# A change to a kernel

A Trainium2 kernel in Tile for eight cores. Each change is traced through the code before it is run; then its result is given, and at the end why.

## The inputs

The reference program's inputs, by name, type and shape, before any split over the cores:

~~~text
x: bfloat16 [8, 2048, 64]
adj: bfloat16 [2048, 2048]
L0_gnn_H: bfloat16 [2048, 64]
L0_gnn_W: bfloat16 [64, 64]
L0_gnn_W_ind: bfloat16 [64, 64]
L0_gnn_a_node: bfloat16 [64]
L0_gnn_a_gn: bfloat16 [64]
L0_gnn_a_ge: bfloat16 [64]
L0_gnn_fcW: bfloat16 [64, 128]
L0_gnn_fcb: bfloat16 [128]
L0_gnn_av: bfloat16 [128]
L1_gnn_W: bfloat16 [64, 64]
L1_gnn_a: bfloat16 [128, 1]
L2_gnn_intervention_value: bfloat16 [1, 64]
L2_gnn_W1: bfloat16 [64, 128]
L2_gnn_b1: bfloat16 [64]
L2_gnn_W2: bfloat16 [64, 64]
L2_gnn_b2: bfloat16 [64]
L3_gnn_embedding: bfloat16 [2048, 16]
L3_gnn_weight: bfloat16 [16, 3, 64, 64]
L3_gnn_bias: bfloat16 [16, 64]
~~~

## The kernel

This version passes the check below. Parts that the changes do not touch are left out, as marked.

~~~python
import contextlib
import numpy as np
import ml_dtypes
import concourse.tile as tile
from concourse import mybir
F32 = mybir.dt.float32
BF = mybir.dt.bfloat16
I16 = mybir.dt.int16
I32 = mybir.dt.int32
A = mybir.AluOpType
AF = mybir.ActivationFunctionType
AX = mybir.AxisListType
GROUP = [list(range(8))]
def input_shard_spec():
    return {"x": (("core_a", "core_b", "hbm"), None, None)}
def tpos(s):
    return (s % 2) * 8 + s // 2
def spos(t):
    return (t % 8) * 2 + t // 8
def col(ap):
    return ap.unsqueeze(1)
def bcast(ap, n):
    return ap.unsqueeze(2).to_broadcast([ap.shape[0], ap.shape[1], n])
def flat(ap):
    return ap.rearrange("p a b -> p (a b)")
def kernel(tc, ins, outs):
    nc = tc.nc
    V, S, P, T = nc.vector, nc.scalar, nc.gpsimd, nc.tensor
# ... lines 29 to 42 left out
    with contextlib.ExitStack() as ctx:
        M = ctx.enter_context(tc.sbuf_pool(name="main", bufs=1))
        def mt(shape, dt, name):
            return M.tile(list(shape), dt, name=name)
# ... lines 47 to 77 left out
        scr = [nc.dram_tensor(f"fb_scratch{i}", [4096], F32, kind="Internal") for i in range(4)]
        ABC = mt([128, 2, 128], BF, "ABC")
        FC = mt([128, 2, 128], BF, "FC")
        W1g = mt([64, 64], BF, "W1g")
        WS = mt([128, 3, 8, 64], BF, "WS")
        W1B = mt([128, 2, 2, 64], BF, "W1B")
        W2B = mt([128, 2, 64], BF, "W2B")
        MB = mt([128, 2, 64], BF, "MB")
        U2B = mt([128, 2, 64], BF, "U2B")
        c2b = mt([128, 64], F32, "c2b")
        BB = mt([128, 8, 64], BF, "BB")
        emb = mt([128, 16, 16], BF, "emb")
        embP = nc.dram_tensor("emb_by_dim", [16, 2, 8, 128], BF, kind="Internal")
# ... lines 91 to 94 left out
        b2b = mt([128, 64], BF, "b2b")
        one_c = mt([128, 1], F32, "one_c")
        mone_c = mt([128, 1], F32, "mone_c")
        warm = mt([128, 1], F32, "warm")
        V.memset(one_c[:], 1.0)
        P.memset(onec[:], 1.0)
        P.memset(chk[:], 1.0)
# ... lines 102 to 112 left out
        G_ = nc.gpsimd
# ... lines 114 to 141 left out
        SA = ctx.enter_context(tc.sbuf_pool(name="sharea", bufs=1))
        maskA = SA.tile([128, 8, 2048], BF, name="maskA", offset=0)
        EP = SA.tile([128, 8, 2048], BF, name="EP", offset=0)
        SH = ctx.enter_context(tc.sbuf_pool(name="share", bufs=1))
        CSt = [SH.tile([128, 4, 512], BF, name=f"CS{q}", offset=4096 * q) for q in range(4)]
        ONTt = [SH.tile([128, 16, 128], BF, name=f"ONT{q}", offset=16384 + 4096 * q) for q in range(4)]
        maskB = [SH.tile([128, 2048], BF, name=f"maskB{q}", offset=4096 * q) for q in range(8)]
        def mask(s):
            return maskA[:, s, :] if s < 8 else maskB[s - 8][:]
        def emit_mask(s):
            V.tensor_scalar(mask(s), adjT[:, tpos(s), :], 0.5, None, A.is_gt)
        xa = mt([128, 16, 64], F32, "xa")
        hin = mt([128, 16, 64], BF, "hin")
        LNP = ctx.enter_context(tc.sbuf_pool(name="lnp", bufs=1))
        def layernorm(xs, c, E=V):
            st = LNP.tile([128, 8, 6], F32, name="ln_st")
            ms = LNP.tile([128, 8], F32, name="ln_ms")
            d = LNP.tile([128, 8], F32, name="ln_d")
            m2 = LNP.tile([128, 8], F32, name="ln_m2")
            nm = LNP.tile([128, 8], F32, name="ln_nm")
            yi = LNP.tile([128, 8], I32, name="ln_y")
            xc = LNP.tile([128, 8, 64], F32, name="ln_xc")
# ... lines 164 to 179 left out
            for s in range(8):
                if s < 4:
                    E.tensor_scalar(xc[:, s, :], xs[:, b + s, :], nm[:, s:s + 1], 0.0, A.add, A.max)
                else:
                    S.activation(xc[:, s, :], xs[:, b + s, :], AF.Relu, bias=nm[:, s:s + 1])
            E.tensor_tensor(hin[:, b:b + 8, :], xc[:], bcast(y, 64), A.mult)
        def effects(ep, v, c, lo, hi, fresh=True):
            for s in range(lo, hi):
                for h in range(2):
                    T.matmul(ep[64 * h:64 * h + 64, :], v[:, s, :], adjT[:, tpos(s), 1024 * h + 512 * c:1024 * h + 512 * c + 512], start=(fresh and s == 0), stop=(s == 15), skip_group_check=not fresh)
        def within(dst, src):
            S.activation(dst, src, AF.Square)
        def transpose_hin(PS, dst, c, eng=None):
            tp = PS.tile([128, 8, 128], BF, name="tr")
            for q in range(4 * c, 4 * c + 4):
                T.transpose(tp[:, q, :], flat(hin[:, 2 * q:2 * q + 2, :]), ident)
            cs = slice(4 * c, 4 * c + 4)
            (V.tensor_copy if c and eng is None else S.copy)(dst[:, cs, :], tp[:, cs, :])
        with contextlib.ExitStack() as l0:
            L = l0.enter_context(tc.sbuf_pool(name="l0", bufs=1))
            LW = l0.enter_context(tc.sbuf_pool(name="l0w", bufs=3))
            PS = l0.enter_context(tc.psum_pool(name="ps0", bufs=1))
            def p_small(shape, dt=F32):
                return PS.tile(shape, dt, name="sm")
            def p_big():
                return PS.tile([128, 1024], F32, name="dp", bufs=2)
            nz = PS.tile([128, 512], F32, name="nz")
# ... lines 207 to 209 left out
            wt = L.tile([64, 2, 64], BF, name="wt")
            for d in range(2):
                S.copy(wt[:, d, :], wtp[:])
            fp = p_small([128, 2])
            T.matmul(fp[:], flat(wt[:]), vecs[0:64, 0:2], start=True, stop=True)
            for h in range(2):
                hp = slice(64 * h, 64 * h + 64)
                S.copy(BD0[hp, h, 64:66], fp[hp, 0:2])
            layernorm(x0s, 1)
            hT = L.tile([128, 8, 128], BF, name="hT")
            HN = L.tile([128, 16, 64], BF, name="HN")
            GN = L.tile([128, 16], BF, name="GN")
            HH = L.tile([128, 16, 64], BF, name="HH")
            GD = L.tile([128, 2, 16], BF, name="GD")
            WH = L.tile([128, 16, 65], BF, name="WH")
            XI = L.tile([128, 16, 65], BF, name="XI")
            sraw = L.tile([128, 16], F32, name="sraw")
            wnode = L.tile([128, 16], F32, name="wnode")
            PAIR = L.tile([128, 16, 2, 64], BF, name="PAIR")
            V.memset(XI[:, :, 64], 1.0)
            for u in range(4):
# ... lines 231 to 237 left out
                o4 = lambda ap: ap.rearrange("p (i s) c -> p i s c", s=2)
                S.copy(o4(HN[:, ss, :]), pv[:, :, :, 0:64])
                V.tensor_copy(GN[:, ss].rearrange("p (i s) -> p i s", s=2), pv[:, :, :, 64])
                V.tensor_copy(sraw[:, ss].rearrange("p (i s) -> p i s", s=2), pv[:, :, :, 65])
                S.copy(o4(XI[:, ss, 0:64]), pv[:, :, :, 66:130])
            V.scalar_tensor_tensor(sraw[:], sraw[:], 0.2, sraw[:], A.mult, A.max)
            within(chk[:, 0:16], sraw[:])
            S.activation(wnode[:], sraw[:], AF.Exp)
            V.tensor_tensor(WH[:, :, 0:64], HN[:], bcast(wnode[:], 64), A.mult)
            V.tensor_copy(WH[:, :, 64], wnode[:])
            Hm = L.tile([128, 16, 64], BF, name="Hm")
            OE = L.tile([128, 8, 512], BF, name="OE")
            cum = L.tile([128, 16, 64], BF, name="cum")
            Rk = L.tile([128, 16, 64], BF, name="Rk")
            cnt = L.tile([128, 16], BF, name="cnt")
            st0 = L.tile([128, 16], F32, name="st0")
            Rd = L.tile([128, 16, 64], BF, name="Rd")
# ... lines 255 to 262 left out
            tot = L.tile([128, 16], F32, name="tot")
# ... lines 264 to 267 left out
            rdp = PS.tile([128, 1024], F32, name="dp", bufs=2)
            for c in range(2):
                T.matmul(rdp[:, 512 * c:512 * c + 512], dif, flat(Rk[:, 8 * c:8 * c + 8, :]), start=True, stop=False)
                T.matmul(rdp[:, 512 * c:512 * c + 512], shf, bcast(cnt[:, 8 * c:8 * c + 8], 64), start=False, stop=True)
            S.copy(flat(Rd[:]), rdp[:])
            vts = {}
            def started(q):
                for s in (2 * q, 2 * q + 1):
                    V.tensor_scalar(CSt[s // 4][:, s % 4, :], iota_p, st0[:, s:s + 1], None, A.is_ge)
            def one_hot_nodes(q):
                for s in (2 * q, 2 * q + 1):
                    onp = PS.tile([128, 512], F32, name="tr")
                    for k in range(4):
                        kb = slice(128 * k, 128 * k + 128)
                        T.matmul(onp[:, kb], CSt[s // 4][:, s % 4, kb], bdif, start=True, stop=True)
                    S.copy(flat(ONTt[s // 4][:, 4 * (s % 4):4 * (s % 4) + 4, :]), onp[:])
            def one_hot_edges(q):
                oep = PS.tile([128, 512], F32, name="oe")
                for h in range(2):
                    s = 2 * q + h
                    T.matmul(oep[64 * h:64 * h + 64, :], Rd[:, s, :], CSt[s // 4][:, s % 4, :], start=True, stop=True)
                V.tensor_tensor(OE[:, q, :], oep[:], iota_pm, A.is_equal)
            HL = Rk
# ... lines 291 to 299 left out
            T.matmul(gdp[:], dif, GN[:], start=True, stop=True)
            S.copy(flat(HH[:]), hdp[:])
            V.tensor_copy(GD[:, 0], gdp[:])
            V.tensor_tensor(flat(HL[:]), hdp[:], flat(HH[:]), A.subtract)
# ... lines 304 to 309 left out
            rden = L.tile([128, 1], F32, name="rden")
            agg = L.tile([128, 64], F32, name="agg")
            ah = L.tile([128, 128], BF, name="ah")
            mn = L.tile([128, 64], F32, name="mn0")
# ... lines 314 to 318 left out
            S.activation(mn[:], mn[:], AF.Exp)
            V.scalar_tensor_tensor(ah[:, 64:128], mn[:], -1.0, agg[:], A.add, A.max)
            tp2 = p_small([128, 64], BF)
            T.transpose(tp2[:], ah[0:64, :], ident[0:64, 0:64])
            ahT = L.tile([128, 2, 64], BF, name="ahT")
            for d in range(2):
                V.tensor_copy(ahT[:, d, :], tp2[:])
            fcb = L.tile([128, 1], F32, name="fcb")
# ... lines 327 to 330 left out
            th = L.tile([128, 128], BF, name="th0")
# ... lines 332 to 335 left out
            RE = L.tile([128, 2, 128], BF, name="RE")
            RS = L.tile([128, 2, 2], BF, name="RS")
# ... lines 338 to 348 left out
            rg = L.tile([128, 16], F32, name="rg")
            def pairs(u):
                zp = (PS.tile([128, 512], F32, name="tr")[:, 0:16] if u >= 6 else nz[:, 64 + 16 * u:80 + 16 * u]).rearrange("p (j c) -> p j c", c=2)
# ... lines 352 to 363 left out
                beta = LW.tile([128, 8], F32, name="beta")
                ese = LW.tile([128, 8], BF, name="ese")
                S.activation(beta[:], zp[:, :, 0], AF.Tanh, scale=0.5)
                V.tensor_scalar(beta[:], beta[:], 0.5, 0.5, A.mult, A.add)
                V.tensor_copy(ese[:], zp[:, :, 1])
                qa = LW.tile([128, 8, 64], BF, name="qa")
                S.activation(qa[:], dp[:, :, 64:128], AF.Identity, bias=one_c[:])
                t1 = LW.tile([128, 8, 64], BF, name="t1")
                V.tensor_tensor(t1[:], dp[:, :, 0:64], bcast(beta[:], 64), A.mult)
                (V if u >= 6 else P).tensor_tensor(qa[:], qa[:], t1[:], A.add)
                V.tensor_scalar(t1[:], qa[:], 1.0, None, A.min)
                S.activation(t1[:], t1[:], AF.Exp, bias=mone_c[:])
                V.tensor_tensor(qa[:], qa[:], t1[:], A.max)
                Vt = LW.tile([128, 8, 65], BF, name="Vt")
                P.tensor_copy(Vt[:, :, 64], ese[:])
                (V if u >= 6 else P).tensor_tensor(Vt[:, :, 0:64], qa[:], bcast(ese[:], 64), A.mult)
                vts[u] = Vt
            def node_sums(u):
                gp = nz[:, 192 + 130 * (u % 2):322 + 130 * (u % 2)].rearrange("p (s c) -> p s c", c=65)
                for si in range(2):
                    s = 2 * u + si
                    for k in range(4):
                        T.matmul(gp[:, si, :], ONTt[s // 4][:, 4 * (s % 4) + k, :], vts[u][:, 4 * si + k, :], start=(k == 0), stop=(k == 3))
                gs = slice(2 * u, 2 * u + 2)
                V.reciprocal(rg[:, gs], gp[:, :, 64])
                for si in range(2):
                    s = 2 * u + si
                    S.activation(PAIR[:, s, 1, :], gp[:, si, 0:64], AF.Identity, bias=mone_c[:], scale=rg[:, s:s + 1])
            eT2 = mt([128, 2, 128], BF, "eT2")
            II = mt([128, 64], BF, "II")
            b1a = mt([128, 1], F32, "b1a")
            b1b = mt([128, 1], F32, "b1b")
            rd = L.tile([128, 16], F32, name="rd")
            cg = L.tile([128, 16], F32, name="cg")
# ... lines 398 to 400 left out
            def industry(g):
                ip = p_small([128, 4, 65])
                for si in range(4):
                    t = tpos(4 * g + si)
                    for k in range(16):
                        T.matmul(ip[:, si, :], adjT[:, k, t * 128:t * 128 + 128], XI[:, spos(k), :], start=(k == 0), stop=(k == 15))
                gs = slice(4 * g, 4 * g + 4)
                V.tensor_scalar(rd[:, gs], ip[:, :, 64], 1.0, None, A.max)
                V.reciprocal(rd[:, gs], rd[:, gs])
                V.tensor_tensor(PAIR[:, gs, 0, :], ip[:, :, 0:64], bcast(rd[:, gs], 64), A.mult)
                P.tensor_tensor(xi[:, gs, :], PAIR[:, gs, 0, :], x0s[:, gs, :], A.add)
            def attn_a(g):
                gs = slice(4 * g, 4 * g + 4)
                P.tensor_tensor(df[:, gs, :], PAIR[:, gs, 1, :], PAIR[:, gs, 0, :], A.subtract)
                tpp = PS.tile([128, 8, 128], BF, name="tr")
                for si in range(4):
                    T.transpose(tpp[:, si, :], PAIR[:, 4 * g + si].rearrange("p k f -> p (k f)"), ident)
                PT = LW.tile([128, 512], BF, name="PT", bufs=1)
                S.copy(PT[:].rearrange("p (s n) -> p s n", n=128), tpp[:, 0:4, :])
                pst[g] = PT
            def attn_b(g):
                PT = pst[g]
                thp = LW.tile([128, 2, 512], BF, name="thp", bufs=1)
                for k2 in range(2):
                    upp = PS.tile([128, 512], F32, name="sm" if k2 and g > 1 else "oe")
                    T.matmul(upp[:], FC[:, k2, :], PT[:], start=True, stop=True)
                    S.activation(thp[:, k2, :], upp[:], AF.Tanh, bias=fcb[:])
                pst[g] = thp
            def attn_c(g):
                thp = pst[g]
                gs = slice(4 * g, 4 * g + 4)
                dps = nz[:, 460:464]
                for si in range(4):
                    T.matmul(dps[:, si:si + 1], thp[:, 1, 128 * si:128 * si + 128], vecs[:, 3:4], start=True, stop=False)
                    T.matmul(dps[:, si:si + 1], thp[:, 0, 128 * si:128 * si + 128], vecs[:, 4:5], start=False, stop=True)
                S.activation(cg[:, gs], dps, AF.Tanh, scale=0.5)
                V.tensor_scalar(cg[:, gs], cg[:, gs], 0.5, 0.5, A.mult, A.add)
                for s in range(4 * g, 4 * g + 4):
                    V.scalar_tensor_tensor(xa[:, s, :], df[:, s, :], cg[:, s:s + 1], xi[:, s, :], A.mult, A.add)
            def prepare():
                wtp = p_small([64, 64], BF)
                T.transpose(wtp[:], W1g[:], ident[0:64, 0:64])
                wt1 = L.tile([64, 2, 64], BF, name="wt1")
# ... lines 444 to 454 left out
                w1d = L.tile([64, 2, 2, 64], BF, name="w1d")
                w2d = L.tile([64, 2, 64], BF, name="w2d")
# ... lines 457 to 474 left out
                w1vd = L.tile([64, 2, 64], BF, name="w1vd")
# ... lines 476 to 500 left out
                    one_hot_edges(u + 1)
                if 0 <= u + 2 < 8:
                    one_hot_nodes(u + 2)
                if 0 <= u < 8:
                    pairs(u)
                if u in (3, 4, 6, 8):
                    industry((3, 4, 6, 8).index(u))
                if 2 <= u < 10:
                    node_sums(u - 2)
                for g, v in enumerate((5, 6, 8, 9)):
                    if u == v:
                        attn_a(g)
                    if u == v + 1:
                        attn_b(g)
                    if u == v + 2:
                        attn_c(g)
                        if g % 2 == 1:
                            layernorm(xa, g // 2)
                for _ in range(2 if u < 5 else 1):
                    next(prep, None)
            for _ in prep:
                pass
            for s in range(16):
                emit_mask(s)
        def safe_path(L1, LW, PS, op):
            hTf = SH.tile([128, 8, 128], BF, name="f_hT", offset=16384)
            HF = SH.tile([128, 16, 64], F32, name="f_h", offset=18432)
            CF = SH.tile([128, 16, 64], F32, name="f_c", offset=22528)
            BT = SH.tile([128, 16, 64], F32, name="f_b", offset=26624)
            sm = L1.tile([128, 16, 4], F32, name="f_sm")
            rows = L1.tile([128, 128], F32, name="f_rows")
            xi1 = L1.tile([128, 16, 65], BF, name="f_xi")
            gf = L1.tile([128, 64], F32, name="f_g")
            fcbf = L1.tile([128, 1], F32, name="f_fcb")
            col1 = L1.tile([128, 8], F32, name="f_col")
            pr = L1.tile([128, 2, 64], BF, name="f_pr")
            df = L1.tile([128, 64], F32, name="f_df")
            ah = L1.tile([64, 128], BF, name="f_ah")
            agg = L1.tile([64, 64], F32, name="f_agg")
            mn = L1.tile([64, 64], F32, name="f_mn")
            ahT = L1.tile([128, 64], BF, name="f_ahT")
            th = L1.tile([128, 2, 128], BF, name="f_th")
            PT = L1.tile([128, 128], BF, name="f_PT")
            row1 = L1.tile([1, 128], F32, name="f_row1")
            def big():
                return LW.tile([128, 2048], BF, name="f_big", bufs=3)
            if True:
                def f32_ps(shape):
                    return PS.tile(shape, F32, name="hp2", bufs=2)
                def bf_ps(shape):
                    return PS.tile(shape, BF, name="tr")
                Hm, al = big(), big()
                hb = LW.tile([128, 1024], BF, name="pt", bufs=6)
                r3 = lambda t: t[:, 0:1024].rearrange("p (s e) -> p s e", e=64)
                P.tensor_scalar(r3(Hm), Hb[:].rearrange("p q h e -> p (q h) e"), 0.0, None, A.is_gt)
                for c in range(2):
                    layernorm(x0s, c, P)
                    transpose_hin(PS, hTf, c, S)
                P.tensor_copy(fcbf[:], vecs[:, 7:8])
                P.memset(xi1[:], 1.0)
                for q in range(8):
                    pp = f32_ps([128, 260])
                    T.matmul(pp[:], hTf[:, q, :], flat(BD0[:]), start=True, stop=True)
                    pv = pp[:].rearrange("p (s c) -> p s c", c=130)
                    qs = slice(2 * q, 2 * q + 2)
                    S.copy(HF[:, qs, :], pv[:, :, 0:64])
                    S.copy(sm[:, qs, 0:2], pv[:, :, 64:66])
                    S.copy(xi1[:, qs, 0:64], pv[:, :, 66:130])
                P.tensor_copy(r3(hb), HF[:])
                P.tensor_copy(col1[:, 0:1], sm[:, 0, 1:2])
                V.scalar_tensor_tensor(sm[:, :, 1], sm[:, :, 1], 0.2, sm[:, :, 1], A.mult, A.max)
                nc.sync.dma_start(scr[0][0:2048].rearrange("(s p) -> p s", p=128), sm[:, :, 1])
                LT = SA.tile([64, 2048], F32, name="f_LT", offset=16384)
                sr = SA.tile([64, 2048], F32, name="f_sr", offset=24576)
                HT = SH.tile([64, 2048], BF, name="f_HT", offset=8192)
                tm = SH.tile([64, 2048], F32, name="f_tm", offset=0)
                nc.sync.dma_start(sr[:], scr[0][0:2048].unsqueeze(0).to_broadcast([64, 2048]))
                for c in range(2):
                    tp = bf_ps([64, 8, 128])
                    for i in range(8):
                        T.transpose(tp[:, i, :], r3(Hm)[:, 8 * c + i, :], ident)
                    S.copy(HT[:, 1024 * c:1024 * c + 1024], flat(tp[:]))
                P.tensor_tensor(LT[:], sr[:], HT[:], A.mult)
                P.tensor_scalar(tm[:], HT[:], -1.0, 1e9, A.add, A.mult)
                P.tensor_tensor(LT[:], LT[:], tm[:], A.add)
                V.tensor_reduce(col1[0:64, 0:1], LT[:], AX.X, A.max)
                P.tensor_scalar(col1[0:64, 1:2], col1[0:64, 0:1], -1.0, None, A.mult)
                S.activation(LT[:], LT[:], AF.Exp, bias=col1[0:64, 1:2])
                V.tensor_reduce(col1[0:64, 2:3], LT[:], AX.X, A.add)
                V.reciprocal(col1[0:64, 3:4], col1[0:64, 2:3])
                P.tensor_scalar(HT[:], LT[:], col1[0:64, 3:4], None, A.mult)
                for c in range(2):
                    tp = bf_ps([128, 8, 64])
                    for i in range(8):
                        s = 8 * c + i
                        T.transpose(tp[:, i, :], HT[:, 128 * s:128 * s + 128], ident[0:64, 0:64])
                    S.copy(al[:, 512 * c:512 * c + 512], flat(tp[:]))
                ap = f32_ps([64, 64])
                for s in range(16):
                    T.matmul(ap[:], r3(al)[:, s, :], r3(hb)[:, s, :], start=(s == 0), stop=(s == 15))
                S.copy(agg[:], ap[:])
                P.tensor_copy(ah[:, 0:64], agg[:])
                P.tensor_scalar(mn[:], agg[:], 0.0, None, A.min)
                S.activation(mn[:], mn[:], AF.Exp)
                V.scalar_tensor_tensor(ah[:, 64:128], mn[:], -1.0, agg[:], A.add, A.max)
                tp = bf_ps([128, 64])
                T.transpose(tp[:], ah[:], ident[0:64, 0:64])
                S.copy(ahT[:], tp[:])
                up = f32_ps([128, 64])
                T.matmul(up[:], FC[:, 1, :], ahT[:], start=True, stop=True)
                S.activation(th[:, 0, 0:64], up[:], AF.Tanh, bias=fcbf[:])
                sp = f32_ps([1, 128])
                T.matmul(sp[:, 0:64], vecs[:, 3:4], th[:, 0, 0:64], start=True, stop=True)
                T.matmul(sp[:, 64:128], vecs[:, 2:3], ahT[:], start=True, stop=True)
                S.copy(row1[:], sp[:])
                nc.sync.dma_start(scr[1][0:128].unsqueeze(0), row1[:])
                nc.sync.dma_start(rows[:], scr[1][0:128].unsqueeze(0).to_broadcast([128, 128]))
                nc.sync.dma_start(scr[2][:].rearrange("(e f) -> e f", f=64), agg[:])
                AG = SA.tile([128, 64, 64], F32, name="f_AG", offset=0)
                nc.sync.dma_start(flat(AG[:]), scr[2][:].unsqueeze(0).to_broadcast([128, 4096]))
                P.tensor_tensor(CF[:], r3(Hm), rows[:, 0:64].unsqueeze(1).to_broadcast([128, 16, 64]), A.mult)
                P.tensor_scalar(BT[:], r3(Hm), -1.0, 1e9, A.add, A.mult)
                P.tensor_tensor(CF[:], CF[:], BT[:], A.add)
                V.tensor_reduce(sm[:, :, 2], CF[:], AX.X, A.max)
                P.tensor_tensor(CF[:], CF[:], bcast(sm[:, :, 2], 64), A.subtract)
                S.activation(CF[:], CF[:], AF.Exp)
                V.tensor_reduce(sm[:, :, 2], CF[:], AX.X, A.add)
                V.reciprocal(sm[:, :, 3], sm[:, :, 2])
                P.tensor_tensor(CF[:], CF[:], bcast(sm[:, :, 3], 64), A.mult)
                P.tensor_tensor(BT[:], rows[:, 64:128].unsqueeze(1).to_broadcast([128, 16, 64]), bcast(sm[:, :, 0], 64), A.add)
                S.activation(BT[:], BT[:], AF.Tanh, scale=0.5)
                P.tensor_scalar(BT[:], BT[:], 0.5, 0.5, A.mult, A.add)
                D = SA.tile([128, 64, 64], F32, name="f_D", offset=16384)
                E = SH.tile([128, 64, 64], F32, name="f_E", offset=0)
                for s in range(16):
                    P.tensor_tensor(D[:], HF[:, s, :].unsqueeze(1).to_broadcast([128, 64, 64]), AG[:], A.subtract)
                    P.tensor_tensor(D[:], D[:], bcast(BT[:, s, :], 64), A.mult)
                    P.tensor_tensor(D[:], D[:], AG[:], A.add)
                    P.tensor_scalar(E[:], D[:], 0.0, None, A.min)
                    S.activation(E[:], E[:], AF.Exp)
                    P.tensor_scalar(D[:], D[:], 0.0, -1.0, A.max, A.add)
                    P.tensor_tensor(D[:], D[:], E[:], A.add)
                    P.tensor_tensor(D[:], D[:], bcast(CF[:, s, :], 64), A.mult)
                    V.tensor_reduce(gf[:], D[:].rearrange("p e f -> p f e"), AX.X, A.add)
                    P.tensor_copy(pr[:, 1, :], gf[:])
                    t = tpos(s)
                    ip = f32_ps([128, 65])
                    for k in range(16):
                        T.matmul(ip[:], adjT[:, k, t * 128:t * 128 + 128], xi1[:, spos(k), :], start=(k == 0), stop=(k == 15))
                    V.tensor_scalar(col1[:, 4:5], ip[:, 64:65], 1.0, None, A.max)
                    V.reciprocal(col1[:, 4:5], col1[:, 4:5])
                    V.tensor_scalar(pr[:, 0, :], ip[:, 0:64], col1[:, 4:5], None, A.mult)
                    tp = bf_ps([128, 128])
                    T.transpose(tp[:], flat(pr[:]), ident)
                    S.copy(PT[:], tp[:])
                    up = f32_ps([128, 2, 128])
                    for k in range(2):
                        T.matmul(up[:, k, :], FC[:, k, :], PT[:], start=True, stop=True)
                    S.activation(th[:], up[:], AF.Tanh, bias=fcbf[:])
                    dps = f32_ps([128, 1])
                    T.matmul(dps[:], th[:, 1, :], vecs[:, 3:4], start=True, stop=False)
                    T.matmul(dps[:], th[:, 0, :], vecs[:, 4:5], start=False, stop=True)
                    S.activation(col1[:, 5:6], dps[:], AF.Tanh, scale=0.5)
                    P.tensor_scalar(col1[:, 5:6], col1[:, 5:6], 0.5, 0.5, A.mult, A.add)
                    P.tensor_tensor(df[:], pr[:, 1, :], pr[:, 0, :], A.subtract)
                    V.scalar_tensor_tensor(df[:], df[:], col1[:, 5:6], pr[:, 0, :], A.mult, A.add)
                    P.tensor_tensor(xa[:, s, :], df[:], x0s[:, s, :], A.add)
                for c in range(2):
                    layernorm(xa, c, P)
                    transpose_hin(PS, hTf, c, S)
                for q in range(8):
                    pp = f32_ps([128, 132])
                    T.matmul(pp[:], hTf[:, q, :], flat(BD1[:]), start=True, stop=True)
                    pv = pp[:].rearrange("p (s c) -> p s c", c=66)
                    qs = slice(2 * q, 2 * q + 2)
                    S.copy(r3(hb)[:, qs, :], pv[:, :, 0:64])
                    S.copy(sm[:, qs, 0:2], pv[:, :, 64:66])
                bh = scr[3][0:2048].rearrange("(h q p) -> h p q", h=2, p=128)
                for h in range(2):
                    nc.sync.dma_start(bh[h], sm[:, h:16:2, 0])
                bB = SA.tile([128, 2048], F32, name="f_bB", offset=0)
                E1 = SA.tile([128, 2048], F32, name="f_E1", offset=8192)
                mk = SA.tile([128, 2048], F32, name="f_mk", offset=16384)
                nc.sync.dma_start(bB[:], scr[3][0:2048].unsqueeze(0).to_broadcast([128, 2048]))
                for t in range(16):
                    s = spos(t)
                    at = Hm
                    nc.sync.dma_start(at[:], ins["adj"][128 * t:128 * t + 128, :])
                    P.tensor_scalar(E1[:], bB[:], sm[:, s, 1:2], None, A.add)
                    V.scalar_tensor_tensor(E1[:], E1[:], 0.2, E1[:], A.mult, A.max)
                    P.tensor_scalar(mk[:], at[:], 0.5, None, A.is_gt)
                    P.tensor_tensor(E1[:], E1[:], mk[:], A.mult)
                    P.tensor_scalar(mk[:], mk[:], -1.0, 9e15, A.add, A.mult)
                    P.tensor_tensor(E1[:], E1[:], mk[:], A.add)
                    V.tensor_reduce(col1[:, 0:1], E1[:], AX.X, A.max)
                    P.tensor_scalar(col1[:, 1:2], col1[:, 0:1], -1.0, None, A.mult)
                    S.activation(E1[:], E1[:], AF.Exp, bias=col1[:, 1:2])
                    V.tensor_reduce(col1[:, 2:3], E1[:], AX.X, A.add)
                    V.reciprocal(col1[:, 3:4], col1[:, 2:3])
                    P.tensor_scalar(al[:], E1[:], col1[:, 3:4], None, A.mult)
                    aT = big() if t == 0 else aT
                    for c in range(2):
                        tp = bf_ps([128, 8, 128])
                        for i in range(8):
                            k = 8 * c + i
                            T.transpose(tp[:, i, :], al[:, 128 * k:128 * k + 128], ident)
                        S.copy(aT[:, 1024 * c:1024 * c + 1024], flat(tp[:]))
                    hp = f32_ps([128, 64])
                    for k in range(16):
                        T.matmul(hp[:], aT[:, 128 * k:128 * k + 128], r3(hb)[:, spos(k), :], start=(k == 0), stop=(k == 15))
                    o = op[s // 4][:, 65 * (s % 4):65 * (s % 4) + 65]
                    S.copy(o[:, 0:64], hp[:])
                    V.memset(o[:, 64:65], 1.0)
        mid = contextlib.ExitStack()
        MID = mid.enter_context(tc.sbuf_pool(name="mid", bufs=1))
        PO = mid.enter_context(tc.psum_pool(name="pse", bufs=1))
        vT = MID.tile([128, 8, 128], BF, name="vT")
        with tc.sbuf_pool(name="l1", bufs=1) as L, tc.sbuf_pool(name="l1w", bufs=4) as LW:
            hT = L.tile([128, 8, 128], BF, name="hT1")
            Gb = L.tile([128, 2, 8, 128], BF, name="Gb")
            RP = L.tile([128, 16, 65], BF, name="RP")
            Kj = L.tile([128, 16], F32, name="Kj")
            F2 = L.tile([128, 16], F32, name="F2")
            if True:
                op = [PO.tile([128, 512], F32, name=f"op{b}") for b in range(4)]
                kinds = "PADPADPADPDAPDAD" * 2
                items = [(s, c) for c in range(2) for s in range(16)]
                tiles = {}
                emitted = []
                def prepare_half(PS, c):
                    cs = slice(4 * c, 4 * c + 4)
                    ss = slice(8 * c, 8 * c + 8)
                    transpose_hin(PS, hT, c)
                    hr = PS.tile([128, 2, 512], F32, name="hr")
                    for q in range(4):
                        T.matmul(hr[:, q // 2, 132 * (q % 2):132 * (q % 2) + 132], hT[:, 4 * c + q, :], flat(BD1[:]), start=True, stop=True)
                    hv = hr[:, :, 0:264].rearrange("p b (s c) -> p b s c", c=66)
                    b4 = lambda ap: ap.rearrange("p (b s) -> p b s", s=4)
                    S.activation(b4(Kj[:, ss]), hv[:, :, :, 64], AF.Exp, scale=0.8)
                    for h in range(2):
                        abp = PS.tile([128, 512], F32, name="abp")
                        T.matmul(abp[:], ABC[:, h, :], flat(hT[:, cs, :]), start=True, stop=True)
                        S.activation(flat(Gb[:, h, cs, :]), abp[:], AF.Exp, scale=0.8)
                    S.activation(b4(F2[:, ss]), hv[:, :, :, 64], AF.Exp, scale=0.2)
                    V.tensor_copy(RP[:, ss, 64], F2[:, ss])
                    for k in range(2):
                        within(b4(chk[:, 16 + 16 * k + 8 * c:24 + 16 * k + 8 * c]), hv[:, :, :, 64 + k])
                    for b in range(2):
                        bs = slice(8 * c + 4 * b, 8 * c + 4 * b + 4)
                        V.tensor_tensor(RP[:, bs, 0:64], hv[:, b, :, 0:64], bcast(F2[:, bs], 64), A.mult)
                def weights(i):
                    s, c = items[i]
                    kind = kinds[i]
                    pt = LW.tile([128, 1024], BF, name="pp" if kind == "P" else "pt", bufs=4 if kind == "P" else 6)
                    pv = pt[:].rearrange("p (h x) -> p h x", h=2)
                    Gv = Gb[:, :, 4 * c:4 * c + 4, :].rearrange("p h q n -> p h (q n)")
                    if kind == "D":
                        V.tensor_scalar(pv, Gv, Kj[:, s:s + 1], 1.0, A.mult, A.max)
                    else:
                        S.activation(pv, Gv, AF.Relu, bias=mone_c[:], scale=Kj[:, s:s + 1])
                    mv = mask(s).rearrange("p (h x) -> p h x", h=2)[:, :, 512 * c:512 * c + 512]
                    (P if kind == "P" else V).tensor_tensor(pv, pv, mv, A.mult)
                    tiles[i] = pt
                def attend(lo, hi):
                    for i in range(lo, hi):
                        for ii in range(i, min(i + 5, hi)):
                            if ii not in emitted and (ii == i or kinds[ii] == "P"):
                                emitted.append(ii)
                                weights(ii)
                        s, c = items[i]
                        mv, pv = mask(s), tiles[i][:]
                        for masked in ([True, False] if kinds[i] != "D" else [False]):
                            for so in range(8 * c, 8 * c + 8):
                                t = tpos(so)
                                lhs = mv[:, 128 * t:128 * t + 128] if masked else pv[:, 512 * (t // 8) + 128 * (t % 4):512 * (t // 8) + 128 * (t % 4) + 128]
                                T.matmul(op[so // 4][:, 65 * (so % 4):65 * (so % 4) + 65], lhs, RP[:, s, :], start=(s == 0 and masked == (kinds[i] != "D") and so % 4 == 0), stop=False, skip_group_check=True)
                def uniform(c):
                    for so in range(8 * c, 8 * c + 8):
                        T.matmul(op[so // 4][:, 65 * (so % 4):65 * (so % 4) + 65], vb[:].to_broadcast([65, 128]), W1E[:], start=False, stop=True, skip_group_check=True)
                rr = L.tile([128, 16], F32, name="rr")
                hp_ = L.tile([128, 8, 64], F32, name="hp_")
                ex = L.tile([128, 8, 64], F32, name="ex1")
                def finish(c, E=V):
                    for b in (2 * c, 2 * c + 1):
                        bs, hs = slice(4 * b, 4 * b + 4), slice(4 * (b % 2), 4 * (b % 2) + 4)
                        ov = op[b][:, 0:260].rearrange("p (s c) -> p s c", c=65)
                        V.reciprocal(rr[:, bs], ov[:, :, 64])
                        V.tensor_tensor(hp_[:, hs, :], ov[:, :, 0:64], bcast(rr[:, bs], 64), A.mult)
                        S.activation(ex[:, hs, :], hp_[:, hs, :], AF.Exp)
                        V.scalar_tensor_tensor(xa[:, bs, :], hp_[:, hs, :], 0.0, xa[:, bs, :], A.max, A.add)
                        V.scalar_tensor_tensor(xa[:, bs, :], ex[:, hs, :], 1.0, xa[:, bs, :], A.min, A.add)
                    layernorm(xa, c, E)
                with tc.psum_pool(name="psd", bufs=1) as PS:
                    for c in range(2):
                        prepare_half(PS, c)
                    misc = PS.tile([128, 512], F32, name="abp")
                    for s in range(16):
                        T.matmul(misc[0:64, 0:1], hin[:, s, :], onec[:], start=(s == 0), stop=(s == 15))
                    V.tensor_scalar(vb[0:64, :], misc[0:64, 0:1], 1e-30, None, A.mult)
                    V.tensor_scalar(chk[:, 0:49], chk[:, 0:49], 1600.0, None, A.is_le)
                    T.matmul(misc[0:1, 64:160], onec[:], chk[:], start=True, stop=True)
                    V.tensor_reduce(flag[:, 0:1], misc[0:1, 64:160], AX.X, A.add)
                    V.tensor_scalar(flagi[:], flag[:, 0:1], 128.0 * 96, None, A.is_lt)
                    attend(0, 16)
                PS = mid.enter_context(tc.psum_pool(name="psg", bufs=1))
                uniform(0)
                unsafe = nc.values_load(flagi[0:1, 0:1], min_val=0, max_val=1)
                finish(0)
                V.tensor_copy(hin[0:1, 0, :], iv[:])
                attend(16, 32)
                uniform(1)
                eps0 = [PO.tile([128, 512], F32, name=f"op{c}") for c in range(2)]
                def early():
                    transpose_hin(PS, vT, 0)
                    for c in range(2):
                        effects(eps0[c], hin, c, 0, 8)
                early()
                finish(1)
                with tc.If(unsafe > 0):
                    op[0:2] = eps0
                    for c in range(2):
                        for h in range(2):
                            T.matmul(eps0[c][64 * h:64 * h + 64, :], ident[:, 0:64], adjT[:, 0, 0:512], start=False, stop=True)
                    safe_path(L, LW, PS, op)
                    finish(0, P)
                    finish(1, P)
                    P.tensor_copy(hin[0:1, 0, :], iv[:])
                    early()
        with mid:
            L = mid.enter_context(tc.sbuf_pool(name="l2", bufs=1))
            LW = mid.enter_context(tc.sbuf_pool(name="l2w", bufs=2))
            for h in range(2):
                nc.sync.dma_start(EP[64 * h:64 * h + 64], embP[:].rearrange("(e t) g j p -> t e (g j p)", t=2)[h:h + 1].to_broadcast([64, 8, 2048]))
            b2m = L.tile([128, 64], F32, name="b2m")
            V.tensor_scalar(b2m[:], b2b[:], -1.0, None, A.add)
            bm16 = b2m[:].unsqueeze(1).to_broadcast([128, 16, 64])
            if True:
                transpose_hin(PS, vT, 1)
                P.tensor_tensor(xa[:], xa[:], bm16, A.add)
                vcur, hprev = hin, flat(vT[:])
                for st in range(3):
                    vn = L.tile([128, 16, 64], BF, name=f"vn{st}")
                    hn = L.tile([128, 1024], BF, name=f"hn{st}")
                    for c in range(2):
                        cs = slice(512 * c, 512 * c + 512)
                        if st == 0:
                            ep, hp2 = eps0[c], PS.tile([128, 512], F32, name="hp2", bufs=2)
                            T.matmul(hp2[:], flat(W1B[:, 0]), hprev[:, cs], start=True, stop=False)
                            effects(ep, vcur, c, 8, 16)
                            eb = LW.tile([128, 512], BF, name="eb")
                            S.copy(eb[:], ep[:])
                            T.matmul(hp2[:], flat(W1B[:, 1]), eb[:], start=False, stop=True)
                        else:
                            hp2 = PO.tile([128, 512], F32, name=f"op{2 * (st % 2) + c}")
                            T.matmul(hp2[:], flat(MB[:]), hprev[:, cs], start=True, stop=False, skip_group_check=True)
                            effects(hp2, vcur, c, 0, 16, False)
                        S.activation(hn[:, cs], hp2[:], AF.Relu, bias=(b1b if st else b1a)[:])
                        vp = PS.tile([128, 8, 64], F32, name="tr" if c else "vp")
                        for q in range(4):
                            T.matmul(flat(vp[:, 2 * q:2 * q + 2, :]), hn[:, 512 * c + 128 * q:512 * c + 128 * q + 128], flat((U2B if st < 2 else W2B)[:]), start=True, stop=True)
                        so = slice(8 * c, 8 * c + 8)
                        if st < 2:
# ... lines 863 to 866 left out
        with tc.sbuf_pool(name="l3", bufs=1) as L:
            every = [L.tile([128, 8, 4, 64], BF, name=f"every{g}") for g in range(4)]
            mine = [L.tile([128, 4, 64], BF, name=f"mine{g}") for g in range(4)]
            HD = L.tile([128, 2, 16, 2, 64], BF, name="HD")
            XR = L.tile([128, 16, 2, 64], BF, name="XR")
            TD = SH.tile([128, 4, 2, 16, 64], BF, name="TD", offset=0)
            UR = SH.tile([128, 16 * 512], BF, name="UR", offset=16384)
            XT = TD[:, 3].rearrange("p b j x -> p (b j x)").rearrange("p (j y) -> p j y", y=128)
# ... lines 875 to 877 left out
            ring += [L.tile([128, 1024], BF, name=f"ur{i}")[:] for i in range(4)]
            late = [rstm, flat(hin[:])] + [L.tile([128, 1024], BF, name=f"vr{i}")[:] for i in range(2)]
# ... lines 880 to 882 left out
            with tc.psum_pool(name="psh", bufs=1) as PS, tc.collective(replica_groups=GROUP, shared_outs=[e[:] for e in every], sems=4) as cc:
                acc = PS.tile([128, 16, 64], F32, name="acc")
                def to_columns(src, i, engs, pos=lambda t: t):
                    for b in range(2):
                        tp = PS.tile([128, 8, 128], BF, name="tr", bufs=2)
                        for t in range(8):
                            T.transpose(tp[:, t, :], src[:, pos(8 * b + t)].rearrange("p k f -> p (k f)"), ident)
                        f = tp[:].rearrange("p t (r j) -> p j (t r)", j=16)
                        for g in range(4):
                            gs = slice(4 * g, 4 * g + 4)
                            o = TD[:, i, b, gs, :] if i < 3 else XT[:, gs, 64 * b:64 * b + 64]
                            (S.copy if engs[b] is S else engs[b].tensor_copy)(o, f[:, gs, :])
                def scaled(i, width, g, on_pool):
                    us, n = [], width // 128
                    for e in range(8):
                        bufs = late if i == 2 else ring
                        at = turn.get(i == 2, 0) % (len(bufs) * 1024)
                        u = bufs[at // 1024][:, at % 1024:at % 1024 + width]
                        turn[i == 2] = at + width
                        (P if on_pool(e) else V).tensor_tensor(u.rearrange("p (j b x) -> p j b x", b=2, x=64), TD[:, i, :, n * g:n * g + n, :].rearrange("p b j x -> p j b x"), EP[:, e, width * g:width * g + width].rearrange("p (j b x) -> p j b x", b=2, x=64), A.mult)
                        us.append(u)
                    return us
                def add(us, i, width, g, js=None):
                    n = width // 128
                    for e in range(8):
                        for jj in js or range(n):
                            T.matmul(acc[:, n * g + jj, :], us[e][:, 128 * jj:128 * jj + 128], WS[:, i, e, :], start=False, stop=(i == 2 and e == 7), skip_group_check=True)
                for g in range(2):
                    T.matmul(flat(acc[:, 8 * g:8 * g + 8, :]), eT2[:, g, :], flat(BB[:]), start=True, stop=False, skip_group_check=True)
                for c in range(2):
                    cs = slice(8 * c, 8 * c + 8)
                    S.copy(HD[:, 0, cs, 0, :], hin[:, cs, :])
                    P.tensor_copy(HD[:, 0, cs, 1, :], hin[:, cs, :])
                to_columns(HD[:, 0], 0, (V, S), spos)
                S.copy(XR[:, :, 0, :], xa[:])
                P.tensor_tensor(XR[:, :, 1, :], xa[:], XR[:, :, 0, :], A.subtract)
                to_columns(XR, 3, (S, S), spos)
                yp = [PS.tile([128, 8, 64], F32, name="yp", bufs=4) for _ in range(2)]
# ... lines 921 to 925 left out
                Y, Z = HD[:, 1], HD[:, 0]
                def doubled(dst, src):
                    for c in range(4):
                        cs = slice(4 * c, 4 * c + 4)
                        (S.copy if c // 2 else V.tensor_copy)(dst[:, cs, :, :], src[c // 2][:, 4 * (c % 2):4 * (c % 2) + 4, :].unsqueeze(2).to_broadcast([128, 4, 2, 64]))
                doubled(Y, yp)
                to_columns(Y, 1, (V, S))
                m0 = [scaled(0, 1024, g, lambda e: e % 4 == 1) for g in range(2)]
                add(m0[0], 0, 1024, 0)
                zp = [PS.tile([128, 4, 64], F32, name="yp", bufs=4) for _ in range(4)]
# ... lines 936 to 940 left out
                for b in range(4):
                    (S.copy if b % 2 else V.tensor_copy)(Z[:, 4 * b:4 * b + 4, :, :], zp[b][:].unsqueeze(2).to_broadcast([128, 4, 2, 64]))
                to_columns(Z, 2, (V, S))
                m1 = scaled(1, 1024, 0, lambda e: e % 4 == 1)
                ov = outs[0][:, :, :].rearrange("b (p j) f -> p b j f", j=16)
                def residual(lo, hi):
                    for j in range(lo, hi):
                        T.matmul(acc[:, j, :], XT[:, j, :], II[:], start=False, stop=False, skip_group_check=True)
                for g in range(4):
# ... lines 950 to 958 left out
                    gs = slice(4 * g, 4 * g + 4)
                    S.copy(mine[g][:], acc[:, gs, :])
                    n = cc.remote_dma_broadcast_einops(every[g][:].rearrange("p r s f -> p r (s f)"), flat(mine[g][:]), remote_sem=cc.sems[g], repeat="R p f -> S p R f")
                    cc.wait_inc(cc.sems[g], n, acquire=[every[g][:]])
# ... lines 963 to 965 left out
~~~

## The check

Each version is built for the chip and then run in the instruction-level simulator with its race detector on. The run must end, and the outputs must be finite and agree with the reference within bounds. A version can fail by a data race, a semaphore race, a deadlock, NaN or inf, wrong values, a read of memory that it has not written, or a refusal by the build. The simulator fills memory that was never written with NaN and refuses most reads of bytes that still belong to an earlier tile. Tile gives a tile its slot at its first write; tiles of one tag take their slots in the order in which the code first writes them, while other ready work may be reordered; a deadlock over slots is found when the kernel is built.

## Change 1, to the kernel above

~~~diff
--- before.py
+++ after.py
@@ -647,9 +647,10 @@
                     ip = f32_ps([128, 65])
                     for k in range(16):
                         T.matmul(ip[:], adjT[:, k, t * 128:t * 128 + 128], xi1[:, spos(k), :], start=(k == 0), stop=(k == 15))
-                    V.tensor_scalar(col1[:, 4:5], ip[:, 64:65], 1.0, None, A.max)
+                    S.copy(col1[:, 4:5], ip[:, 64:65])
+                    P.tensor_scalar(col1[:, 4:5], col1[:, 4:5], 1.0, None, A.max)
                     V.reciprocal(col1[:, 4:5], col1[:, 4:5])
-                    V.tensor_scalar(pr[:, 0, :], ip[:, 0:64], col1[:, 4:5], None, A.mult)
+                    S.activation(pr[:, 0, :], ip[:, 0:64], AF.Copy, scale=col1[:, 4:5])
                     tp = bf_ps([128, 128])
                     T.transpose(tp[:], flat(pr[:]), ident)
                     S.copy(PT[:], tp[:])
@@ -687,7 +688,8 @@
                     at = Hm
                     nc.sync.dma_start(at[:], ins["adj"][128 * t:128 * t + 128, :])
                     P.tensor_scalar(E1[:], bB[:], sm[:, s, 1:2], None, A.add)
-                    V.scalar_tensor_tensor(E1[:], E1[:], 0.2, E1[:], A.mult, A.max)
+                    P.tensor_scalar(mk[:], E1[:], 0.2, None, A.mult)
+                    P.tensor_tensor(E1[:], E1[:], mk[:], A.max)
                     P.tensor_scalar(mk[:], at[:], 0.5, None, A.is_gt)
                     P.tensor_tensor(E1[:], E1[:], mk[:], A.mult)
                     P.tensor_scalar(mk[:], mk[:], -1.0, 9e15, A.add, A.mult)
@@ -710,7 +712,7 @@
                         T.matmul(hp[:], aT[:, 128 * k:128 * k + 128], r3(hb)[:, spos(k), :], start=(k == 0), stop=(k == 15))
                     o = op[s // 4][:, 65 * (s % 4):65 * (s % 4) + 65]
                     S.copy(o[:, 0:64], hp[:])
-                    V.memset(o[:, 64:65], 1.0)
+                    S.copy(o[:, 64:65], one_c[:])
         mid = contextlib.ExitStack()
         MID = mid.enter_context(tc.sbuf_pool(name="mid", bufs=1))
         PO = mid.enter_context(tc.psum_pool(name="pse", bufs=1))
~~~

### Trace

1. Hunks in order.
 - Hunk 1a: the max over the `ip[:, 64:65]` column becomes `S.copy(col1[:, 4:5], ip[:, 64:65])` plus an in-place `P.tensor_scalar` max. It touches PSUM tag "hp2" (bufs=2) and column 4 of `f_col`.
 - Hunk 1b: the scaling into `pr[:, 0, :]` moves from V to `S.activation(..., AF.Copy, scale=col1[:, 4:5])`. It touches the same bank, `f_pr` (BF) and `col1`.
 - Hunk 2: a V fused multiply-max on `E1` becomes two P instructions with `mk` as temporary (SA pool, offset 16384).
 - Hunk 3: the ones column `o[:, 64:65]` goes from a V memset to an S copy of `one_c`. It touches the `op` banks and `one_c`.

2. Hunk 1a: may these engines touch these operands? `ip` is PSUM, read only by S. The P instruction names `col1[:, 4:5]` twice, and `col1 = L1.tile([128, 8], F32, name="f_col")` is SBUF. The Trainium skill's PSUM page bars GpSimd from PSUM; no P operand here is there. Shapes are [128,1] throughout. `ip` has 65 columns, and all of them are written by 16 matmuls, k=0 with start and k=15 with stop, so column 64 holds the count because `P.memset(xi1[:], 1.0)` fills column 64 of `xi1` and the later copies fill only 0:64.

3. Order of the new chain: S writes column 4, P rewrites it, V takes the reciprocal in place, S reads it as scale. Each link crosses engines and shares tile `f_col`, so Tile records RAW edges and emits the semaphores; the change adds no hand-made wait and removes none. Trip s=0: a count of 0 becomes 1, reciprocal 1. Trip s=7: the S copy overwrites column 4 after trip 6's activation read it; this WAR pair lies on tracked accesses to one tile. Trip s=15 is the same, and column 5 (`col1[:, 5:6]`) is separate. In the next phase only columns 0 to 3 are used.

4. Hunk 1b: is a per-partition scale on Copy a legal activation? The skill's ScalarE page describes ACTIVATE as func(scale*in+bias), with scale an immediate or a [128,1] pointer. `col1[:, 4:5]` is such a pointer in fp32, and bias stays at its default. The page also says copy is filler in every table set, so Tanh and Exp around it cost at most table loads. Output is `pr[:, 0, :]`, [128,64] BF in SBUF, matching `ip[:, 0:64]`. The arithmetic is the product in fp32, rounded to BF, as before.

5. Does the longer hold on `ip` jam the "hp2" slots? Per trip the first writes are `ip`, `up`, `dps`, three tiles over two slots. At s=0, `dps` takes the slot `ip` leaves, and its first matmul follows `th`, which follows `PT`, which follows `pr`, hence after the last `ip` reader. At s=1 `ip` needs `up`'s slot, whose reader `S.activation(th[:], up[:], ...)` precedes. At s=15 the alternation continues. No reader of an older tile depends on a newer one, so no cycle arises.

6. Hunk 2: is `mk` free to be written earlier? `mk` spans 16384 to 24576 bytes, `E1` 8192 to 16384, `bB` 0 to 8192, so the three are disjoint. `mk` replaces part of `f_D`, whose last read is the s=15 `V.tensor_reduce(gf[:], ...)`; that feeds `pr`, `xa` and the layer norms that precede this loop's data. Its first write now waits for that release; nothing before the release needs `mk`.

7. Values at t=0: `E1` = b + a, `mk` = 0.2·E1, `E1` = max(E1, mk), then `P.tensor_scalar(mk[:], at[:], 0.5, None, A.is_gt)` replaces `mk` entirely before the mask product. At t=8, `mk` still holds the old (mask−1)·9e15, but the new instruction writes all 2048 columns first. At t=15 likewise. All operands are SBUF F32, [128,2048]. Both P instructions use matching partitions, so each Q7 core reads only what it wrote itself, and the cross-core staleness the skill warns of has no path.

8. Hunk 3: who wrote `one_c`? `V.memset(one_c[:], 1.0)` in pool `main`, open for the whole kernel, as [128,1] F32. The destination `o[:, 64:65]` is [128,1] of an F32 PSUM tile, so the 4-byte write rule holds. At t=0, s=0, bank op0 columns 0:65; t=1, s=2, columns 130:195; t=8, s=1, columns 65:130; t=15, s=15, bank op3 columns 195:260. Every s is visited once, so `V.reciprocal(rr[:, bs], ov[:, :, 64])` reads 1.0. S now does both writes of the slice, and V's later reads depend on both through the tile. Removing V from the bank removes one cross-engine pairing.

9. Partly hidden: `layernorm` is not altered. No new tile or tag appears, so space is unchanged.

10. Weighing: no step ended in a fault. The riskiest new access is the earlier write of `mk` over `f_D`'s bytes, closed by the complete reading of `D` in `V.tensor_reduce(gf[:], ...)` and by the full rewrite of `mk` before its mask use. A smaller doubt is the builder's acceptance of Copy with a pointer scale, and of a Pool max between two tensors. The forecast is a pass.

Verdict before the run: it passes the check (chance of passing: 90 in 100).

### Result

The version was refused by the build.

~~~text
AssertionError: tensor_tensor on nc.gpsimd: max with in0 dt.float32, in1 dt.float32 and out dt.float32 has no Pool-engine datapath: with a floating-point out the Pool engine runs only pow, or add, subtract and mult on floating-point inputs (neuron-cc: NCC_IBIR766 "the Pool engine only supports pow/add/subtract/mult for float TensorTensor", or NCC_IXCG966 / NCC_IXCG083 when in0 is a 32- or 64-bit integer); use nc.vector.tensor_tensor
~~~

## Trying a fix

The message refuses a `tensor_tensor` on `nc.gpsimd` whose op is max with float32 inputs and output: Pool takes only pow, add, subtract and mult there. Hunk 2 adds the only such line printed, `P.tensor_tensor(E1[:], E1[:], mk[:], A.max)`, as `E1` and `mk` are both F32. Step 10 merely doubted it. The other max and min on P are `tensor_scalar` forms, which the passing kernel already uses, as in `P.tensor_scalar(E[:], D[:], 0.0, None, A.min)`. A repair must supply max(x, 0.2x) without that op. Moving the line to V would build, but would leave the Vector engine one full-width instruction, as before the change. Instead `mk` = -0.8·min(x, 0) and `E1` = x + `mk`: for x ≥ 0 that is x, for x < 0 it is x - 0.8x = 0.2x.

~~~diff
--- before.py
+++ after.py
@@ -689,6 +689,6 @@
                     nc.sync.dma_start(at[:], ins["adj"][128 * t:128 * t + 128, :])
                     P.tensor_scalar(E1[:], bB[:], sm[:, s, 1:2], None, A.add)
-                    P.tensor_scalar(mk[:], E1[:], 0.2, None, A.mult)
-                    P.tensor_tensor(E1[:], E1[:], mk[:], A.max)
+                    P.tensor_scalar(mk[:], E1[:], 0.0, -0.8, A.min, A.mult)
+                    P.tensor_tensor(E1[:], E1[:], mk[:], A.add)
                     P.tensor_scalar(mk[:], at[:], 0.5, None, A.is_gt)
                     P.tensor_tensor(E1[:], E1[:], mk[:], A.mult)
~~~

Both lines now use Pool forms that the passing kernel has: a two-op `tensor_scalar` and a float add. Instruction count, tiles and space stay as in the change. Negative values gain a rounding of about one part in ten million of x, small against the bounds. The `AF.Copy` line with a pointer scale stands earlier and raised nothing; a refusal of it later in the build, or of the `one_c` copy, is the remaining risk. A pass is likely. Chance of passing: 90 in 100.

The patched version passed the check.

The run confirms that the refusal is gone and that all three hunks build and pass together; no hunk was run alone, and the patched version was not run on a chip. For the check the patch cures the fault: the leaky step stays on Pool in two instructions, with no order added and no part of the change given up. Only the rounding of negative inputs differs. No other printed Pool `tensor_tensor` uses max or min.

## Why change 1 failed

This refusal goes by the form, operation and dtypes of a Pool instruction, so buffers, slots and order play no part in it. The list of allowed two-tensor operations comes from the message. Before the change the multiply and the max ran as one fused instruction on the Vector engine, `V.scalar_tensor_tensor(E1[:], E1[:], 0.2, E1[:], A.mult, A.max)`, so the Pool rule did not reach them.

On a chip. The build refuses this version, so no program exists and nothing reaches a chip.

The trace in hindsight. Step 7 went wrong. It checked values, shapes and partitions and noted "All operands are SBUF F32", assuming that a Pool two-tensor max exists. Step 10 did name "a Pool max between two tensors", but as a smaller doubt, ranked below the earlier write of `mk`. The patched version keeps that write and passed. Whether the run took the arm `with tc.If(unsafe > 0)`, in which the write stands, is not printed.

The printed code gave a hint: its Pool `tensor_tensor` calls use mult, add and subtract, while a two-tensor max goes to V, as in `V.tensor_tensor(qa[:], qa[:], t1[:], A.max)`. That is a pattern, not a rule; the builder's rule had to be known.

Step 7's remark that each Q7 core reads only its own writes holds here for `E1` and `mk`, which start at the same partition. The doubt about Copy with a pointer scale is answered for the check by the patched version, which keeps it.

To carry over. When a fused Vector instruction is split into Pool instructions, check each new Pool operation by its form and dtype. With a floating-point output, a Pool `tensor_tensor` may be only pow, or add, subtract or mult on floating-point inputs; a max is refused by the build, although Pool `tensor_scalar` with max stands in this kernel.
